# A change to a kernel

A Trainium2 kernel in raw Bass. Each change is traced through the code before it is run; then its result is given, and at the end why.

## The inputs

From the reference program:

~~~python
kernel_name = 'mk_hybrid_d2_jaxref_r8_84f127'
~~~

The reference program's inputs, by name, type and shape:

~~~text
L0_attn_a_x: float32 [2, 1024, 128]
L0_attn_a_x_r: float32 [128]
L0_attn_a_x_w: float32 [128]
L0_attn_a_x_k: float32 [128]
L0_attn_a_x_v: float32 [128]
L0_attn_a_x_a: float32 [128]
L0_attn_a_x_b: float32 [128]
L0_attn_a_x_g: float32 [128]
L0_attn_a_W_r: float32 [128, 128]
L0_attn_a_W_w: float32 [128, 128]
L0_attn_a_W_k: float32 [128, 128]
L0_attn_a_W_v: float32 [128, 128]
L0_attn_a_W_a: float32 [128, 128]
L0_attn_a_W_b: float32 [128, 128]
L0_attn_a_W_g: float32 [128, 128]
L0_attn_a_W_o: float32 [128, 128]
L0_attn_a_b_o: float32 [128]
L0_attn_a_gn_w: float32 [128]
L0_attn_a_gn_b: float32 [128]
L0_attn_b_gamma1: float32 [128]
L0_attn_b_beta1: float32 [128]
L0_attn_b_wq: float32 [128, 16, 8]
L0_attn_b_wk: float32 [128, 16, 8]
L0_attn_b_wv: float32 [128, 16, 8]
L0_attn_b_wo: float32 [16, 8, 128]
L0_attn_b_w1: float32 [128, 512]
L0_attn_b_b1: float32 [512]
L0_attn_b_w2: float32 [512, 128]
L0_attn_b_b2: float32 [128]
L0_ffn_W_router: float32 [128, 4]
L0_ffn_W1: float32 [4, 128, 512]
L0_ffn_b1: float32 [4, 512]
L0_ffn_Wo: float32 [512, 128]
L0_ffn_bo: float32 [128]
L0_ffn_ln_gamma: float32 [128]
L0_ffn_ln_beta: float32 [128]
L1_attn_a_Wq: bfloat16 [1024, 128]
L1_attn_a_bq: bfloat16 [1024]
L1_attn_a_Wk: bfloat16 [1024, 128]
L1_attn_a_bk: bfloat16 [1024]
L1_attn_a_Wv: bfloat16 [1024, 128]
L1_attn_a_bv: bfloat16 [1024]
L1_attn_a_Wo: bfloat16 [128, 1024]
L1_attn_a_bo: bfloat16 [128]
L1_attn_b_in_proj_w: float32 [128, 544]
L1_attn_b_conv_k: float32 [4, 1, 544]
L1_attn_b_conv_b: float32 [544]
L1_attn_b_theta: float32 [1, 1, 32, 8, 1]
L1_attn_b_decay_slopes: float32 [28]
L1_attn_b_anchor_slopes: float32 [4]
L1_attn_b_score_scale: float32 [32]
L1_attn_b_deriv_logits: float32 [3]
L1_attn_b_W_re: float32 [8, 8]
L1_attn_b_W_im: float32 [8, 8]
L1_attn_b_norm_scale: float32 [16]
L1_attn_b_out_proj_w: float32 [256, 128]
L1_ffn_Wq: float32 [128, 2560]
L1_ffn_Wkv: float32 [128, 5120]
L1_ffn_Ws: float32 [128, 40]
L1_ffn_Wd: float32 [128, 40]
L1_ffn_Wo: float32 [64, 640]
~~~

## The kernel

This version passes the check below. Parts that the changes do not touch are left out, as marked.

~~~python
from contextlib import ExitStack, contextmanager
import concourse.bass as bass
import numpy as np
from concourse import mybir
F32 = mybir.dt.float32
BF16 = mybir.dt.bfloat16
ALU = mybir.AluOpType
ACT = mybir.ActivationFunctionType
AX = mybir.AxisListType
P = 128
BATCH = 2
SEQ = 1024
TOKENS = BATCH * SEQ
TILES = TOKENS // P
CHUNK = 512
# ... lines 16 to 18 left out
        self.eng, self.sem, self.n, self.at = eng, sem, 0, 0
# ... lines 20 to 30 left out
        before = self.n
# ... lines 32 to 36 left out
        self.at = 0
class Core:
# ... lines 39 to 41 left out
        sb = lambda name, shape, dt=F32: ctx.enter_context(nc.sbuf_tensor(name, shape, dt))
# ... lines 43 to 45 left out
        self.ident = sb("identity", [P, P])
        self.banks = ctx.enter_context(nc.psum_tensor("banks", [P, 8, CHUNK], F32))
        self.ps = [self.banks[:, i, :] for i in range(8)]
# ... lines 49 to 62 left out
    def col(self, ap, n=P):
        return ap.unsqueeze(2).to_broadcast([P, ap.shape[1], n])
# ... lines 65 to 102 left out
def act_copy_transposed(core, act, dst, full, empty, turn=0):
    for g in range(CHUNKS):
        act.wait_ge(full, turn + g + 1)
        core.nc.scalar.copy(dst[:, g * CHUNK:(g + 1) * CHUNK], core.ps[g % 2][:]).then_inc(empty, 1)
def load_stage(core):
    nc = core.nc
    with ExitStack() as ctx:
        loaded = core.semaphore(ctx, "residual_in")
        block = core.block(ctx)
        @block.sync
        def _(sp):
            sp.dma_start(core.x[:], core.dram["x"].rearrange("b (t p) c -> p (b t) c", p=P)).then_inc(loaded, 16)
            sp.dma_start(core.ident[:], core.dram["identity"]).then_inc(loaded, 16)
# ... lines 116 to 123 left out
def rwkv_stage(core):
    nc, d = core.nc, core.dram
    H, K = 16, 8
    STEPS = 64
# ... lines 128 to 133 left out
    RING = 7
# ... lines 135 to 137 left out
    with ExitStack() as ctx:
        sb = lambda name, shape, dt=F32: ctx.enter_context(nc.sbuf_tensor(tag + name, shape, dt))
        sem = lambda name: core.semaphore(ctx, tag + name)
# ... lines 141 to 206 left out
        block = core.block(ctx)
# ... lines 208 to 216 left out
        def _(pe):
# ... lines 218 to 307 left out
            def apply_borders(m):
# ... lines 309 to 314 left out
                for t in range(4):
                    col = group(m).start + t
# ... lines 317 to 325 left out
            def variances(h):
                for b, c in enumerate(half_of(h)):
                    pe.wait_ge(dev_squared, 2 * h + b + 1)
                    at = 32 * (2 * h + b)
                    mm(core.ps[3][at:at + 32, :], pool2[:, 0, :], dev[:, chunk_of(c)], start=True, stop=True,
                       tile_position=(0, at), skip_group_check=True).then_inc(var_full, 1)
# ... lines 332 to 371 left out
        def _(act):
            def root(c):
                act_tile_rstd(core, act, stat, tiles_of(c), var_ready, rstd_ready, c + 1)
            def copy_tokens(c):
                act.wait_ge(xt_full, c + 1)
                nc.scalar.copy(core.xt[:, chunk_of(c)], core.ps[c]).then_inc(xt_copied, 1)
            func = {"w": (ACT.Sigmoid, -1.0), "k": (ACT.Tanh, 1.0), "g": (ACT.Sigmoid, 1.0)}
            def place(i):
                n = ORDER[i]
                for c in range(CHUNKS):
# ... lines 382 to 391 left out
                    f, scale = func.get(n, (ACT.Copy, 1.0))
                    nc.scalar.activation(dst, src, f, scale=scale).then_inc(proj_ready, 1)
# ... lines 394 to 412 left out
            def copy_state(n, s, b):
# ... lines 414 to 416 left out
                nc.scalar.copy(state[:, s % 2, b * PER:(b + 1) * PER], lot(6 + b, s % 2)).then_inc(x_copied, 1)
# ... lines 418 to 425 left out
            def copy_turned(m):
# ... lines 427 to 429 left out
                nc.scalar.copy(dst, core.ps[m % 2]).then_inc(wide_copied, 1)
# ... lines 431 to 446 left out
        def _(pool):
# ... lines 448 to 453 left out
            g.tensor_copy(state[:, 1, :, K:ROWS], eye[:].unsqueeze(1).to_broadcast([P, COLS, K])).then_inc(pads_clear, 1)
# ... lines 455 to 457 left out
            for q in range(BLOCKS):
                i = q % 2
                pool.wait_ge(kv_ready, q * 4 + 4)
                for s in range(BLOCK):
# ... lines 462 to 472 left out
                    if n:
# ... lines 474 to 477 left out
                        g.tensor_tensor(yr[:, j, :, :, slot].rearrange("p r c -> p c r"), before,
                                        seq["r"][:, :, n:n + 1].to_broadcast([P, COLS, ROWS]), ALU.mult).then_inc(yr_ready, 1)
            pool.wait_ge(x_copied, STEPS * 2 + 2)
            g.tensor_tensor(yr[:, 1, :, :, BLOCK - 1].rearrange("p r c -> p c r"), state[:, 1],
                            seq["r"][:, :, STEPS:STEPS + 1].to_broadcast([P, COLS, ROWS]), ALU.mult).then_inc(yr_ready, 1)
            g.tensor_tensor(core.x[:], core.x[:], core.row(bo[:]), ALU.add).then_inc(bo_added, 1)
            for m in range(6):
                pool.wait_ge(wide_full, m + 1)
                pool.wait_ge(border_ready, m // 2 * 4 + 4)
                g.tensor_tensor(wide[:, group(m)].rearrange("p n (h k) -> p n h k", k=K), borders[:, group(m)].unsqueeze(2).to_broadcast([P, 4, H, K]),
                                head[:].unsqueeze(1).unsqueeze(3).to_broadcast([P, 4, H, K]), ALU.mult).then_inc(fix_ready, 1)
        @block.vector
        def _(dve):
# ... lines 491 to 585 left out
            def widen(m):
                v.tensor_tensor(wide[:, group(m)].rearrange("p n (h k) -> p n h k", k=K), last[:, group(m), K:ROWS].unsqueeze(2).to_broadcast([P, 4, H, K]),
                                head[:].unsqueeze(1).unsqueeze(3).to_broadcast([P, 4, H, K]), ALU.mult).then_inc(wide_ready, 1)
# ... lines 589 to 602 left out
            for m in (6, 7):
                dve.wait_ge(wide_full, m + 1)
                v.tensor_tensor(wide[:, group(m)].rearrange("p n (h k) -> p n h k", k=K), borders[:, group(m)].unsqueeze(2).to_broadcast([P, 4, H, K]),
                                head[:].unsqueeze(1).unsqueeze(3).to_broadcast([P, 4, H, K]), ALU.mult).then_inc(fix_last, 1)
# ... lines 607 to 645 left out
def routed_ffn_stage(core, tag):
    nc, d = core.nc, core.dram
    E, I = 4, 512
# ... lines 649 to 652 left out
    with ExitStack() as ctx:
        sb = lambda name, shape, dt=F32: ctx.enter_context(nc.sbuf_tensor(tag + name, shape, dt))
        sem = lambda name: core.semaphore(ctx, tag + name)
# ... lines 656 to 682 left out
        block = core.block(ctx)
        @block.sync
        def _(sp):
# ... lines 686 to 688 left out
            for part in range(PARTS):
                sp.dma_start(b1[part * GAP:part * GAP + E], d["b1"]).then_inc(b1_in, 16)
# ... lines 691 to 777 left out
        def _(act):
            def copy_tokens(c):
                act.wait_ge(xt_full, c + 1)
                nc.scalar.copy(core.xt[:, chunk_of(c)], xt_ps).then_inc(xt_copied, 1)
            def copy_hot(c):
                act.wait_ge(hot_full, c + 1)
                nc.scalar.copy(hot_t[:, chunk_of(c)], hot_ps[0:ROWS, :]).then_inc(hot_copied, 1)
# ... lines 785 to 815 left out
        def _(dve):
# ... lines 817 to 872 left out
            v.tensor_copy(select[:], core.ident[0:E, 0:E].unsqueeze(2).to_broadcast([E, E, P])).then_inc(select_ready, 1)
# ... lines 874 to 892 left out
def linear_attention_stage(core):
    nc, d = core.nc, core.dram
    H, M, F = 16, 8, 512
# ... lines 896 to 900 left out
    with ExitStack() as ctx:
        sb = lambda name, shape, dt=F32: ctx.enter_context(nc.sbuf_tensor(tag + name, shape, dt))
        sem = lambda name: core.semaphore(ctx, tag + name)
# ... lines 904 to 913 left out
        recip = sb("recip", [P, TILES, H])
# ... lines 915 to 939 left out
        block = core.block(ctx)
        @block.sync
        def _(sp):
            with nc.allow_non_contiguous_dma("a scale and a bias per partition"):
                sp.dma_start(gamma[:], d["la_gamma"].unsqueeze(1)).then_inc(gamma_in, 16)
                sp.dma_start(beta[:], d["la_beta"].unsqueeze(1)).then_inc(gamma_in, 16)
# ... lines 946 to 1087 left out
        def _(act):
            def copy_ln(c):
# ... lines 1090 to 1092 left out
                nc.scalar.activation(core.xt[:, chunk_of(c)], turn_ps, ACT.Identity, bias=beta[:], scale=gamma[:]).then_inc(ln_copied, 1)
            def copy_values(c):
                act.wait_ge(v_full, c + 1)
                nc.scalar.copy(v1[:, span(c), 0:P], v_ps.rearrange("p (t n) -> p t n", n=P)).then_inc(v_ready, 1)
            def copy_att(c):
                act.wait_ge(att_full, c + 1)
                nc.scalar.copy(att_t[:, chunk_of(c)], turn_ps).then_inc(att_copied, 1)
            def copy_ln2(c):
                act.wait_ge(ln2_full, c + 1)
                nc.scalar.activation(core.xt[:, chunk_of(c)], turn_ps, ACT.Identity, bias=beta[:], scale=gamma[:]).then_inc(ln2_copied, 1)
# ... lines 1103 to 1108 left out
            def gelu_out(c):
                for half in range(2):
                    part = y[:, 4 * c + 2 * half:4 * c + 2 * half + 2, :]
                    act.wait_ge(y_ready, 2 * c + half + 1)
                    nc.scalar.activation(part, part, ACT.Gelu).then_inc(y_gelu, 1)
# ... lines 1114 to 1161 left out
        def _(dve):
            v = nc.vector
            step = Chain(dve, dve_step)
            def normalise(i, c, dst, src, ready):
                dve.wait_ge(rstd_ready[i], c + 1)
                for t in tiles_of(c):
                    step.later(v.tensor_scalar(dst[:, t, :], src[:, t, :], moments[i][:, t, 0:1], stat[i][:, 1, t:t + 1], ALU.subtract, ALU.mult))
# ... lines 1169 to 1178 left out
            def mask_sums(b):
# ... lines 1180 to 1182 left out
                step.later(v.tensor_tensor(kv[:, b, 0:P].rearrange("p (h c) -> p h c", c=M), sums_ps[:, 0:P].rearrange("p (h c) -> p h c", c=M),
                                           head[:].unsqueeze(2).to_broadcast([P, H, M]), ALU.mult))
                step(v.tensor_tensor(kv[:, b, P:KV], head[:], sums_ps[:, P:P + 1].to_broadcast([P, H]), ALU.mult))
                dve.sem_inc(sums_ready, 1)
            def divide(c):
                dve.wait_ge(num_full, c + 1)
                step(v.reciprocal(recip[:, span(c)], den_ps[c % 2][:, 0:4 * H].rearrange("p (t h) -> p t h", h=H)))
                v.tensor_tensor(att[:, span(c)].rearrange("p t (h c) -> p t h c", c=M), num_ps[c % 2].rearrange("p (t h c) -> p t h c", h=H, c=M),
                                recip[:, span(c)].unsqueeze(3).to_broadcast([P, 4, H, M]), ALU.mult).then_inc(att_ready, 1)
# ... lines 1192 to 1202 left out
            def add_result(c):
                if c == 0:
                    dve.wait_ge(res_added, CHUNKS)
                for half in range(2):
                    part = slice(4 * c + 2 * half, 4 * c + 2 * half + 2)
                    dve.wait_ge(y_gelu, 2 * c + half + 1)
                    step.later(v.tensor_tensor(core.x[:, part], core.x[:, part], y[:, part], ALU.add))
# ... lines 1210 to 1242 left out
            normalise(2, 2, ln, add1, ln2_ready)
            add_bias(0)
            normalise(2, 3, ln, add1, ln2_ready)
            add_result(0)
            for c in range(1, CHUNKS):
                add_bias(c)
# ... lines 1249 to 1264 stand in the diff
        self.v = sb("v", [P, self.T, 2, 65])
        self.v_hi, self.v_lo = sb("v_hi", [P, 2, self.T, 2, 65], BF16), sb("v_lo", [P, 2, self.T, 2, 65], BF16)
        self.negmax = sb("negmax", [P, 2])
# ... lines 1268 to 1277 stand in the diff
        self.exp_done = sem("exp_done")
# ... lines 1279 to 1286 stand in the diff
        self.v_split_hi = sem("v_split_hi")
        self.v_split = sem("v_split")
# ... lines 1289 to 1295 stand in the diff
        b, t = j // self.T % 2, j % self.T
        if j:
            pe.wait_ge(self.exp_done, 2 * j)
        for half in range(2):
            for h in range(2):
                rows = slice(64 * h, 64 * h + 64)
                ins = self.nc.tensor.matmul(self.core.ps[2 * h + half], self.q[rows, b, t * P:(t + 1) * P],
# ... lines 1303 to 1371 stand in the diff
        sp.wait_ge(ready, 2 * j + 2)
        if j >= 2:
            sp.wait_ge(self.av_done, 2 * (j - 2) + 2)
        sp.dma_start(dst[:, j % 2], src[:, j % 2], transpose=True).then_inc(self.turned[j % 2], 16)
    def dve_max(self, dve, j, h):
# ... lines 1377 to 1389 stand in the diff
        act.wait_ge(self.ones_ready, 1)
        self.nc.scalar.copy(self.v_hi[:, unit % 2], self.v[:]).then_inc(self.v_split_hi, 1)
    def dve_split_values(self, dve, unit):
        dve.wait_ge(self.v_split_hi, unit + 1)
        self.nc.vector.tensor_tensor(self.v_lo[:, unit % 2], self.v[:], self.v_hi[:, unit % 2], ALU.subtract).then_inc(self.v_split, 1)
class TransferStream:
    T = SEQ // P
    LAG = 2
    RING = 3
    BY_PE = 3
    BY_DMA = T - BY_PE
    def __init__(self, core, ctx, tag, sums):
        nc = self.nc = core.nc
        self.core = core
        self.sums = core.ps[sums]
        sb = lambda name, shape, dt=F32: ctx.enter_context(nc.sbuf_tensor(tag + name, shape, dt))
        sem = lambda name: core.semaphore(ctx, tag + name)
        self.q, self.kt = sb("q", [P, 2, SEQ]), sb("k_t", [P, 2, SEQ])
# ... lines 1408 to 1410 left out
        self.p = sb("p", [P, 2, 2, SEQ])
        self.p_hi, self.p_lo = (sb(n, [P, self.RING, 2, self.BY_DMA * P], BF16) for n in ("p_hi", "p_lo"))
        self.t_hi, self.t_lo = (sb(n, [P, self.RING, 2 * self.BY_DMA, P], BF16) for n in ("t_hi", "t_lo"))
# ... lines 1414 to 1416 left out
        self.recip = sb("recip", [P, 2])
# ... lines 1418 to 1421 left out
        self.exp_done = sem("exp_done")
        self.hi_ready = sem("p_hi_ready")
# ... lines 1424 to 1426 left out
        self.av_done = sem("av_done")
# ... lines 1428 to 1437 left out
    def scores(self, pe, j):
        b, t = j // self.T % 2, j % self.T
        if j:
            pe.wait_ge(self.exp_done, 2 * j - 1)
        if j >= 2:
            pe.wait_ge(self.u_copied, j - 1)
        for half in range(2):
            for h in range(2):
                rows = slice(64 * h, 64 * h + 64)
# ... lines 1447 to 1453 left out
    def transpose(self, pe, j):
        pe.wait_ge(self.exp_done, 2 * j + 2)
        for g in range(2 * self.BY_PE):
            h, at = g // self.BY_PE, (self.BY_DMA + g % self.BY_PE) * P
            ins = self.nc.tensor.transpose(self.spent(j)[:, g * P:(g + 1) * P], self.p[:, j % 2, h, at:at + P], self.core.ident[:])
        ins.then_inc(self.u_full, 1)
    def values(self, pe, j):
# ... lines 1461 to 1467 left out
        t_hi, t_lo = self.t_hi[:, j % self.RING], self.t_lo[:, j % self.RING]
        u_hi, u_lo = self.u_hi[:, j % self.RING], self.u_lo[:, j % self.RING]
        for h in range(2):
            at = (j % 2) * 130 + h * 65
            for k in range(self.T):
                n = self.BY_DMA * h + k
                hi, lo = t_hi[:, n % (2 * self.BY_DMA)], t_lo[:, n % (2 * self.BY_DMA)]
                if k >= self.BY_DMA:
                    n = self.BY_PE * h + k - self.BY_DMA
                    hi, lo = u_hi[:, n], u_lo[:, n]
                for i, (p, v) in enumerate(((hi, self.v_hi), (hi, self.v_lo), (lo, self.v_hi))):
                    ins = self.nc.tensor.matmul(self.sums[:, at:at + 65], p, v[:, b, k, h, :],
                                                start=(k == 0 and i == 0), stop=(k == self.T - 1 and i == 2))
        ins.then_inc(self.av_done, 1)
    def act_exp(self, act, j, h):
# ... lines 1483 to 1487 left out
        self.nc.scalar.activation(self.p[:, j % 2, h, :], self.core.banks[:, first:first + 2, :], ACT.Exp,
                                  bias=self.negmax[:, j % 2, h:h + 1]).then_inc(self.exp_done, 1)
    def act_hi(self, act, j, h):
        act.wait_ge(self.exp_done, 2 * j + h + 1)
        if j >= self.RING:
            self.wait_turned(act, j - self.RING)
        self.nc.scalar.copy(self.p_hi[:, j % self.RING, h, :], self.p[:, j % 2, h, 0:self.BY_DMA * P]).then_inc(self.hi_ready, 1)
    def act_copy(self, act, j):
        act.wait_ge(self.u_full, j + 1)
        if j >= self.RING:
            act.wait_ge(self.av_done, j - self.RING + 1)
        self.nc.scalar.copy(self.u[:, j % self.RING].rearrange("p g n -> p (g n)"), self.spent(j)).then_inc(self.u_copied, 1)
    def pool_lo(self, pool, j, h):
        pool.wait_ge(self.hi_ready, 2 * j + h + 1)
        if j >= self.RING:
            self.wait_turned(pool, j - self.RING)
        self.nc.gpsimd.tensor_tensor(self.p_lo[:, j % self.RING, h, :], self.p[:, j % 2, h, 0:self.BY_DMA * P], self.p_hi[:, j % self.RING, h, :],
                                     ALU.subtract).then_inc(self.lo_ready, 1)
    def pool_split(self, pool, j):
        pool.wait_ge(self.u_copied, j + 1)
        if j >= self.RING:
            pool.wait_ge(self.av_done, j - self.RING + 1)
        self.nc.gpsimd.tensor_tensor(self.u_lo[:, j % self.RING], self.u[:, j % self.RING], self.u_hi[:, j % self.RING],
                                     ALU.subtract).then_inc(self.u_split, 1)
    def turn(self, sp, j, part):
        src, dst, ready = ((self.p_hi, self.t_hi, self.hi_ready), (self.p_lo, self.t_lo, self.lo_ready))[part]
        sp.wait_ge(ready, 2 * j + 2)
        if j >= self.RING:
            sp.wait_ge(self.av_done, j - self.RING + 1)
        sp.dma_start(dst[:, j % self.RING], src[:, j % self.RING].rearrange("p h n -> p (h n)"), transpose=True).then_inc(self.turned[j % self.RING], 16)
    def dve_max(self, dve, j, h):
        dve.wait_ge(self.s_full, 2 * j + h + 1)
        if j >= 2:
            dve.wait_ge(self.exp_done, 2 * (j - 2) + h + 1)
# ... lines 1522 to 1524 left out
    def dve_normalise(self, dve, j):
        dve.wait_ge(self.av_done, j + 1)
        at = (j % 2) * 130
        o = self.sums[:, at:at + 130].rearrange("p (h c) -> p h c", h=2)
        self.nc.vector.reciprocal(self.recip[:], o[:, :, 64]).then_inc(self.recip_ready, 1)
        dve.wait_ge(self.recip_ready, j + 1)
        self.nc.vector.tensor_tensor(self.o[:, j // self.T % 2, j % self.T], o[:, :, 0:64], self.core.col(self.recip[:], 64),
                                     ALU.mult).then_inc(self.o_ready, 1)
    def act_split_values(self, act, unit, ready):
        act.wait_ge(*ready)
        act.wait_ge(self.ones_ready, 1)
        if unit >= 2:
            act.wait_ge(self.av_done, (unit - 1) * self.T)
        self.nc.scalar.copy(self.v_hi[:, unit % 2], self.v[:]).then_inc(self.v_split_hi, 1)
    def pool_split_values(self, pool, unit):
        pool.wait_ge(self.v_split_hi, unit + 1)
        self.nc.gpsimd.tensor_tensor(self.v_lo[:, unit % 2], self.v[:], self.v_hi[:, unit % 2], ALU.subtract).then_inc(self.v_split, 1)
def attention_stage(core):
    nc, d = core.nc, core.dram
    PAIRS = 8
    UNITS = PAIRS * BATCH
    tag = "at_"
    with ExitStack() as ctx:
        sb = lambda name, shape, dt=F32: ctx.enter_context(nc.sbuf_tensor(tag + name, shape, dt))
        sem = lambda name: core.semaphore(ctx, tag + name)
# ... lines 1550 to 1555 left out
        rope = sb("rope", [P, 4, SEQ])
        xt_parts = sb("xt_parts", [P, 3, TOKENS], BF16)
        straight, crossed, swapped = (sb(n, [P, 4, CHUNK]) for n in ("straight", "crossed", "swapped"))
        o_t = sb("o_t", [P, SEQ])
        moments, stat = sb("moments", [P, TILES, 8]), sb("stat", [P, 2, TILES])
        rest = sb("rest", [P, 2, CHUNK])
        hs = TransferStream(core, ctx, tag, sums=6)
        STEPS = UNITS * hs.T
        q_in, rope_in, rows_in, widened = sem("q_in"), sem("rope_in"), sem("rows_in"), sem("widened")
        var_ready, rstd_ready, normed = sem("var_ready"), sem("rstd_ready"), sem("normed")
        xt_full, hi_ready, mid_ready, rest_ready, lo_ready = (sem(n) for n in ("xt_full", "hi_ready", "mid_ready", "rest_ready", "lo_ready"))
# ... lines 1567 to 1577 left out
        block = core.block(ctx)
# ... lines 1579 to 1705 left out
        def _(act):
            def root(c):
                act_tile_rstd(core, act, stat, tiles_of(c), var_ready, rstd_ready, c + 1)
            def high_part(c):
                act.wait_ge(xt_full, c + 1)
                nc.scalar.copy(xt_parts[:, 0, chunk_of(c)], core.ps[4 + c]).then_inc(hi_ready, 1)
            def middle_part(c):
                act.wait_ge(rest_ready, c + 1)
                nc.scalar.copy(xt_parts[:, 1, chunk_of(c)], rest[:, c % 2]).then_inc(mid_ready, 1)
# ... lines 1715 to 1726 left out
            def copy_outputs(unit, n):
                act.wait_ge(ot_full, unit * 2 + n + 1)
                nc.scalar.copy(o_t[:, n * CHUNK:(n + 1) * CHUNK], spare).then_inc(ot_ready, 1)
# ... lines 1730 to 1773 left out
        def _(dve):
# ... lines 1775 to 1783 left out
            def rest_of(c):
                dve.wait_ge(hi_ready, c + 1)
                if c >= 2:
                    dve.wait_ge(mid_ready, c - 1)
                v.tensor_tensor(rest[:, c % 2], core.ps[4 + c], xt_parts[:, 0, chunk_of(c)], ALU.subtract).then_inc(rest_ready, 1)
            def low_part(c):
                dve.wait_ge(mid_ready, c + 1)
                v.tensor_tensor(xt_parts[:, 2, chunk_of(c)], rest[:, c % 2], xt_parts[:, 1, chunk_of(c)], ALU.subtract).then_inc(lo_ready, 1)
# ... lines 1792 to 1845 left out
            for j in range(STEPS):
# ... lines 1847 to 1856 left out
                if j >= hs.LAG:
                    hs.dve_normalise(dve, j - hs.LAG)
            for j in range(STEPS - hs.LAG, STEPS):
                hs.dve_normalise(dve, j)
            for n in range(2):
                add_outputs(UNITS - 1, n)
def expert_attention_stage(core, tag):
    nc, d = core.nc, core.dram
    H, E, D, TOP = 8, 5, 64, 3
    PAIRS = H // 2
    UNITS = PAIRS * BATCH
    ED = E * D
    ROWS_OUT = (P, P, ED - 2 * P)
    T = SEQ // P
# ... lines 1871 to 1873 left out
    with ExitStack() as ctx:
        sb = lambda name, shape, dt=F32: ctx.enter_context(nc.sbuf_tensor(tag + name, shape, dt))
        sem = lambda name: core.semaphore(ctx, tag + name)
# ... lines 1877 to 1887 left out
        tok = sb("tok", [P, 2, T, 2, D])
        routed = sb("routed", [P, 2, E, D])
        z = sb("z", [P, TILES, ED])
        z_t = sb("z_t", [P, 3, P])
        hs = HeadStream(core, ctx, tag, sums=5)
        STEPS = UNITS * T
# ... lines 1894 to 1905 left out
        dve_step, pool_step, z_ready = sem("dve_step"), sem("pool_step"), sem("z_ready")
# ... lines 1907 to 1927 left out
        def row_of(tile):
            return tile // T % BATCH * T + tile % T
# ... lines 1930 to 1935 left out
        block = core.block(ctx)
        @block.sync
        def _(sp):
# ... lines 1939 to 1946 left out
            for j in range(STEPS):
                for part in range(2):
                    hs.turn(sp, j, part)
        @block.tensor
        def _(pe):
            def turn_tokens(c):
                pe.wait_ge(normed, c + 1)
                for t in range(4):
                    ins = nc.tensor.transpose(token_bank(c)[:, t * P:(t + 1) * P], core.xn[:, 4 * c + t, :], core.ident[:])
# ... lines 1956 to 1974 left out
            def project(n, out):
                tile, kind, h = kind_of(n)
                at = row_of(tile) * P
                nc.tensor.matmul(out[:, 0:ED], core.xt[:, at:at + P], w[:, kind * H + tile // (T * BATCH) * 2 + h, :],
                                 start=True, stop=True).then_inc(proj_full, 1)
            def turn(unit, m, out):
                pe.wait_ge(tok_ready, unit * T + 4 * (m // 2 + 1))
                for t in range(4):
                    ins = nc.tensor.transpose(out[:, t * P:(t + 1) * P], tok[:, m % 2, 4 * (m // 2) + t].rearrange("p h c -> p (h c)"),
                                              core.ident[:])
                ins.then_inc(qk_full, 1)
            def turn_out(k, tile):
                pe.wait_ge(z_ready, STEPS - 2 * T + tile + 1)
# ... lines 1988 to 1991 left out
                for i, n in enumerate(ROWS_OUT):
                    ins = nc.tensor.transpose(last_ps[0:n, i * P:(i + 1) * P], z[:, tile, i * P:i * P + n], core.ident[:])
# ... lines 1994 to 2019 left out
            for j in range(STEPS):
# ... lines 2021 to 2028 left out
                finishing = done_in(t) if unit + 1 == UNITS else ()
                if j == STEPS - T:
                    pe.wait_ge(product_ready, first(STEPS) // 2)
                if j + 1 < STEPS:
                    if t in (3, 7) and unit + 1 < UNITS:
                        pe.wait_ge(qk_ready, (unit + 1) * 4 + t // 4 * 2 + 2)
# ... lines 2035 to 2045 stand in the diff
                for k, tile in finishing[0:1]:
                    project_out(k, tile)
                if turning:
                    pe.wait_ge(hs.exp_done, 2 * j + 3)
                    for i in range(2):
                        turn(unit + 1, t // 4 * 2 + i, core.ps[i])
# ... lines 2052 to 2064 left out
        def _(act):
            def copy_tokens(c):
                act.wait_ge(xt_full, c + 1)
                nc.scalar.copy(core.xt[:, c * CHUNK:(c + 1) * CHUNK], token_bank(c)).then_inc(xt_copied, 1)
# ... lines 2069 to 2089 left out
            def place(unit, m, src):
                chunk = slice((m // 2) * CHUNK, (m // 2 + 1) * CHUNK)
                act.wait_ge(qk_full, unit * 4 + m + 1)
                nc.scalar.activation((hs.kt if m % 2 else hs.q)[:, unit % 2, chunk], src, ACT.Copy,
                                     scale=1.0 if m % 2 else float(D) ** -0.5).then_inc(qk_ready, 1)
            def place_out(k):
                act.wait_ge(zt_full, k + 1)
                if k:
                    act.wait_ge(y_full, k)
                nc.scalar.copy(z_t[:, 0:2].rearrange("p j c -> p (j c)"), last_ps[:, 0:2 * P])
                n = ROWS_OUT[2]
# ... lines 2101 to 2107 stand in the diff
            hs.act_split_values(act, 0, (v_ready, T))
            for j in range(STEPS):
# ... lines 2110 to 2121 stand in the diff
                    hs.act_split_values(act, unit, (v_ready, (unit + 1) * T))
                if not last:
                    hs.act_exp(act, j + 1, 1)
                    hs.act_hi(act, j + 1, 1)
                if t in (2, 6) and unit + 1 < UNITS:
                    for i in range(2):
                        place(unit + 1, t // 4 * 2 + i, core.ps[i])
# ... lines 2129 to 2134 left out
        def _(pool):
            g = nc.gpsimd
            hs.fill(pool)
            step = Chain(pool, pool_step)
            for e in range(E):
                ins = g.memset(mask[:, :, :, :, e], float(E - 1 - e))
            ins.then_inc(counts_clear, 1)
            def route(j):
                unit, t = j // T, j % T
                tile = unit % BATCH * T + t
# ... lines 2145 to 2151 stand in the diff
                    step(g.tensor_tensor(z[:, tile, :], one, two, ALU.add))
                else:
                    step(g.tensor_tensor(z[:, tile, :], z[:, tile, :], one, ALU.add))
                    step(g.tensor_tensor(z[:, tile, :], z[:, tile, :], two, ALU.add))
                pool.sem_inc(z_ready, 1)
            for j in range(STEPS):
                unit, t = j // T, j % T
# ... lines 2159 to 2164 left out
        def _(dve):
# ... lines 2166 to 2169 left out
            def normalise(c):
                dve.wait_ge(rstd_ready, c + 1)
                for t in range(4 * c, 4 * c + 4):
                    ins = v.tensor_scalar(core.xn[:, t, :], core.x[:, t, :], moments[:, t, 0:1], stat[:, 1, t:t + 1], ALU.subtract, ALU.mult)
# ... lines 2174 to 2176 left out
            def part(t, pairs, tiles):
                return t[:, pairs[0]:pairs[-1] + 1, :, 2 * tiles[0]:2 * tiles[-1] + 2].rearrange("p r w n e -> p (r w) n e")
            def choose(pairs, tiles, experts):
                own, count, behind = part(gate, pairs, tiles), part(mask, pairs, tiles), tight(lost, pairs, tiles)
                beat = [tight(beats[e], pairs, tiles) for e in range(E - 1)]
                for e in experts:
                    step.later(v.tensor_tensor(beat[e], own[:, :, :, e:e + 1].to_broadcast([P, *own.shape[1:3], E - 1 - e]), own[:, :, :, e + 1:E],
# ... lines 2184 to 2189 left out
            def keep(pairs, tiles):
                own, count, behind = part(gate, pairs, tiles), part(mask, pairs, tiles), tight(lost, pairs, tiles)
                step(v.tensor_tensor(count[:, :, :, 0:E - 1], count[:, :, :, 0:E - 1], behind, ALU.subtract))
# ... lines 2193 to 2195 left out
            def apply_gates(n, bank):
# ... lines 2197 to 2201 left out
                v.tensor_tensor(qk_product[:, tile % 2, kind] if kind < 2 else v_product[:, tile % 2],
                                core.banks[:, bank:bank + 2, 0:ED].rearrange("p h (c e) -> p h c e", e=E),
                                gate[:, tile // (T * BATCH), 1 if kind == 0 else 0, row:row + 2, :].unsqueeze(2).to_broadcast([P, 2, D, E]),
                                ALU.mult).then_inc(product_ready, 1)
            def sum_values(tile):
# ... lines 2207 to 2209 left out
                v.tensor_reduce(hs.v[:, tile % T, :, 0:D], v_product[:, tile % 2], AX.X, ALU.add).then_inc(v_ready, 1)
# ... lines 2211 to 2258 left out
            for j in range(STEPS):
# ... lines 2260 to 2269 left out
                    hs.dve_max(dve, j + 1, 1)
                for k, tile in finishing[0:1]:
                    add_out(k, tile)
                beside(1)
                if t == 0 and unit:
                    hs.dve_split_values(dve, unit)
                if j + T < TOTAL:
# ... lines 2277 to 2283 stand in the diff
                    add_out(k, tile)
                if j < E - 1:
# ... lines 2286 to 2292 stand in the diff
def ssm_stage(core):
    nc, d = core.nc, core.dram
    K, H = 32, 8
    TAPS = 4
    BLOCKS = 2
    UNITS = BLOCKS * BATCH
# ... lines 2299 to 2303 left out
    with ExitStack() as ctx:
        sb = lambda name, shape, dt=F32: ctx.enter_context(nc.sbuf_tensor(tag + name, shape, dt))
        sem = lambda name: core.semaphore(ctx, tag + name)
        w_in, taps = sb("w_in", [P, 4 * P + K]), sb("taps", [P, TAPS, 4 * P + K])
        w_tap = sb("w_tap", [P, TAPS, 4 * P + K])
        xt_pad = sb("xt_pad", [P, BATCH, SEQ + TAPS])
        bias, bias_s = sb("bias", [P, 4]), sb("bias_s", [P, 1])
        theta, turn_bias = sb("theta", [P, BLOCKS]), sb("turn_bias", [P, BLOCKS])
        scale, scaled_bias = sb("scale", [P, 1]), sb("scaled_bias", [P, 1])
# ... lines 2313 to 2320 left out
        ones, turns = sb("ones", [P, SEQ]), sb("turns", [P, SEQ])
        angle = [sb(f"angle{i}", [P, SEQ]) for i in range(2)]
        value = [sb(f"value{i}", [P, SEQ]) for i in range(2)]
        poly = [sb(f"poly{i}", [P, SEQ]) for i in range(3)]
        cos = [sb(f"cos{n}", [P, SEQ]) for n in range(UNITS)]
        sin = [sb(f"sin{n}", [P, SEQ]) for n in range(UNITS)]
        num = [[sb(f"num{n}{i}", [P, SEQ]) for i in range(2)] for n in range(UNITS)]
        gate = [sb(f"gate{n}", [P, SEQ]) for n in range(UNITS)]
# ... lines 2329 to 2352 left out
        rows = lambda c: slice(K * c, K * (c + 1))
        CONSTS = 15
        block = core.block(ctx)
        @block.sync
        def _(sp):
# ... lines 2358 to 2362 left out
            pairs = ((slopes[:, 0:1], d["ss_slopes"]), (logits[:], d["ss_logits"].partition_broadcast(P)),
                     (theta[:], d["ss_theta"].rearrange("j p -> p j")), (bias[:], d["ss_bias"].rearrange("m p -> p m")),
                     (bias_s[:], d["ss_bias_s"]), (scale[:], d["ss_scale"]), (dist[:], d["ss_dist"]),
# ... lines 2366 to 2374 left out
        def _(pe):
            mm = nc.tensor.matmul
            def turn_tokens(c):
# ... lines 2378 to 2380 left out
                for t in range(4):
                    ins = nc.tensor.transpose(core.ps[4 + c % 2][:, t * P:(t + 1) * P], core.xn[:, 4 * c + t, :], core.ident[:])
# ... lines 2383 to 2388 left out
            def value_half(n, half):
# ... lines 2390 to 2398 left out
                convolve(core.ps[2 * (n % 2) + half], slice(at, at + P), c).then_inc(value_full, 1)
            def scores():
                pe.wait_ge(w_ready, 2)
                pe.wait_ge(xt_copied, CHUNKS)
                for k in range(TAPS):
                    for c in range(CHUNKS):
                        at = (c % 2) * CHUNK + k
                        ins = mm(score_ps[rows(c), :], w_tap[:, k, SCORES:SCORES + K], xt_pad[:, c // 2, at:at + CHUNK],
                                 start=(k == 0), stop=(k == TAPS - 1), tile_position=(0, K * c), skip_group_check=True)
                ins.then_inc(score_full, 1)
            def gates(n):
# ... lines 2410 to 2416 left out
                for half in range(2):
                    ins = convolve(core.ps[2 * (n % 2) + half], slice(at, at + P), 2 * batch_of(n) + half)
# ... lines 2419 to 2433 left out
            def power(n):
# ... lines 2435 to 2438 left out
                for i, square in enumerate((cos[n], sin[n])):
                    for half in range(2):
                        c = 2 * b + half
                        mm(power_ps[rows(c), :], gather[:, j, :], square[:, half * CHUNK:(half + 1) * CHUNK],
                           start=(j == 0 and i == 0), stop=False, tile_position=(0, K * c), skip_group_check=True)
            def finish_power(b):
                if b == 0:
                    pe.wait_ge(den2_ready, 1)
                for c in range(2 * b, 2 * b + 2):
                    ins = mm(power_ps[rows(c), :], eps_eye[rows(c), :], den2[rows(c), :], start=False, stop=True,
                             tile_position=(K * c, K * c), skip_group_check=True)
# ... lines 2450 to 2526 left out
        def _(act):
            a = nc.scalar
            def copy_tokens(c):
                act.wait_ge(xt_full, c + 1)
                at = TAPS - 1 + (c % 2) * CHUNK
                a.copy(xt_pad[:, c // 2, at:at + CHUNK], core.ps[4 + c % 2][:]).then_inc(xt_copied, 1)
            def keep_value(n):
# ... lines 2534 to 2540 left out
                a.activation(angle[n % 2][:], pair(n % 2), ACT.Identity, bias=turn_bias[:, j:j + 1],
                             scale=theta[:, j:j + 1]).then_inc(angle_ready, 1)
                a.activation(value[n % 2][:], pair(n % 2), ACT.Identity, bias=bias[:, j:j + 1]).then_inc(value_kept, 1)
            def line(n):
# ... lines 2545 to 2549 left out
                a.activation(poly[n % 3][:], value[n % 2][:], ACT.Identity, bias=mix[:, 1:2], scale=mix[:, 5:6]).then_inc(line_done, 1)
            def waves(n):
                act.wait_ge(reduced, n + 1)
                a.activation(sin[n][:], angle[n % 2][:], ACT.Sin)
                a.activation(cos[n][:], angle[n % 2][:], ACT.Sin, scale=0.5).then_inc(half_ready, 1)
                act.wait_ge(half_ready, n + 1)
                a.activation(cos[n][:], cos[n][:], ACT.Square, scale=float(np.sqrt(2.0))).then_inc(waves_ready, 1)
# ... lines 2557 to 2567 left out
            def root(b):
                act.wait_ge(power_inv, b + 1)
                part = slice(2 * K * b, 2 * K * (b + 1))
                a.activation(factor[part, :], factor[part, :], ACT.Sqrt).then_inc(factor_ready, 1)
# ... lines 2572 to 2589 left out
            a.activation(score[:], score_ps, ACT.Identity, bias=scaled_bias[:], scale=scale[:]).then_inc(score_ready, 1)
# ... lines 2591 to 2596 left out
            a.copy(carry[:], carry_ps[:, 0:1]).then_inc(carry_ready, 1)
# ... lines 2598 to 2651 left out
        def _(dve):
# ... lines 2653 to 2687 left out
            def invert(b):
                dve.wait_ge(power_full, b + 1)
                part = slice(2 * K * b, 2 * K * (b + 1))
                v.reciprocal(factor[part, :], power_ps[part, :]).then_inc(power_inv, 1)
# ... lines 2692 to 2703 left out
            def apply_last_factors(half):
                part = slice(half * CHUNK, (half + 1) * CHUNK)
# ... lines 2706 to 2802 left out
        core = Core(nc, dram, ctx)
# ... lines 2804 to 2863 left out
    at = _np.arange(SEQ, dtype=_np.float32)
# ... lines 2865 to 2895 left out
~~~

## The check

Each version is built for the chip and then run in the instruction-level simulator with its race detector on. The run must end, and the outputs must be finite and agree with the reference within bounds. A version can fail by a data race, a semaphore race, a deadlock, NaN or inf, wrong values, a read of memory that it has not written, or a refusal by the build. The simulator fills memory that was never written with NaN and refuses most reads of bytes that still belong to an earlier tile.

## Change 1, to the kernel above

~~~diff
--- before.py
+++ after.py
@@ -1249,16 +1249,11 @@
                 add_result(c)
 class HeadStream:
     T = SEQ // P
-    KEPT = CHUNK // P
-    TURNED = 2 * T - KEPT
-    WIDTH = (CHUNK, SEQ)
-    START = (0, CHUNK)
-    HOME = 4
+    TURNED = 2 * T
     def __init__(self, core, ctx, tag, sums):
         nc = self.nc = core.nc
         self.core = core
         self.sums = core.ps[sums]
-        self.home = core.ps[self.HOME]
         sb = lambda name, shape, dt=F32: ctx.enter_context(nc.sbuf_tensor(tag + name, shape, dt))
         sem = lambda name: core.semaphore(ctx, tag + name)
         self.q, self.kt = sb("q", [P, 2, SEQ]), sb("k_t", [P, 2, SEQ])
@@ -1268,10 +1263,8 @@
         self.p = sb("p", [P, 2, 2, SEQ])
         self.p_hi, self.p_lo = (sb(n, [P, 2, self.TURNED * P], BF16) for n in ("p_hi", "p_lo"))
         self.t_hi, self.t_lo = (sb(n, [P, 2, self.TURNED, P], BF16) for n in ("t_hi", "t_lo"))
-        self.r_hi, self.r_lo = (sb(n, [P, 2, CHUNK], BF16) for n in ("r_hi", "r_lo"))
-        self.minus = sb("minus", [P, P], BF16)
         self.recip = sb("recip", [P, 2])
-        self.o = sb("o", [P, 2, self.T, 2, 64])
+        self.o = sb("o", [P, self.T, 2, 64])
         self.ones_ready = sem("ones_ready")
         self.s_full = sem("s_full")
         self.max_ready = sem("max_ready")
@@ -1279,8 +1272,6 @@
         self.hi_ready = sem("p_hi_ready")
         self.lo_ready = sem("p_lo_ready")
         self.turned = [sem(f"turned{i}") for i in range(2)]
-        self.r_turned, self.r_copied = sem("r_turned"), sem("r_copied")
-        self.minus_ready, self.r_full, self.r_split = sem("minus_ready"), sem("r_full"), sem("r_split")
         self.av_done = sem("av_done")
         self.recip_ready = sem("recip_ready")
         self.o_ready = sem("o_ready")
@@ -1289,7 +1280,7 @@
     def wait_turned(self, eng, j):
         eng.wait_ge(self.turned[j % 2], 32 * (j // 2 + 1))
     def part(self, t, j, h):
-        return t[:, j % 2, self.START[h]:self.START[h] + self.WIDTH[h]]
+        return t[:, j % 2, h * SEQ:(h + 1) * SEQ]
     def fill(self, pool):
         self.nc.gpsimd.memset(self.v[:, :, :, 64:65], 1.0).then_inc(self.ones_ready, 1)
     def scores(self, pe, j):
@@ -1303,69 +1294,37 @@
                                             self.kt[rows, b, half * CHUNK:(half + 1) * CHUNK], start=True, stop=True)
                 if half:
                     ins.then_inc(self.s_full, 1)
-    def transpose(self, pe, j):
-        pe.wait_ge(self.exp_done, 2 * j + 1)
-        if j:
-            pe.wait_ge(self.r_split, j)
-        for k in range(self.KEPT):
-            at = CHUNK + k * P
-            ins = self.nc.tensor.matmul(self.home[:, k * P:(k + 1) * P], self.p[:, j % 2, 0, at:at + P], self.core.ident[:],
-                                        start=k == 0, stop=k == self.KEPT - 1, is_transpose=True)
-        ins.then_inc(self.r_turned, 1)
-    def subtract(self, pe, j):
-        if j == 0:
-            pe.wait_ge(self.minus_ready, 1)
-        pe.wait_ge(self.r_copied, j + 1)
-        self.nc.tensor.matmul(self.home, self.minus[:], self.r_hi[:, j % 2], start=False, stop=True, skip_group_check=True).then_inc(self.r_full, 1)
     def values(self, pe, j, h):
         b = j // self.T % 2
         self.wait_turned(pe, j)
         if h == 0:
-            pe.wait_ge(self.r_split, j + 1)
             if j:
                 pe.wait_ge(self.o_ready, j)
             if j % self.T == 0:
                 pe.wait_ge(self.v_split, j // self.T + 1)
         at = (j % 2) * 130 + h * 65
         for k in range(self.T):
-            if h == 0 and k >= self.KEPT:
-                block = slice((k - self.KEPT) * P, (k - self.KEPT + 1) * P)
-                hi, lo = self.r_hi[:, j % 2, block], self.r_lo[:, j % 2, block]
-            else:
-                n = self.START[h] // P + k
-                hi, lo = self.t_hi[:, j % 2, n], self.t_lo[:, j % 2, n]
+            hi, lo = self.t_hi[:, j % 2, self.T * h + k], self.t_lo[:, j % 2, self.T * h + k]
             for i, (p, v) in enumerate(((hi, self.v_hi), (hi, self.v_lo), (lo, self.v_hi))):
                 ins = self.nc.tensor.matmul(self.sums[:, at:at + 65], p, v[:, b, k, h, :],
                                             start=(k == 0 and i == 0), stop=(k == self.T - 1 and i == 2))
         ins.then_inc(self.av_done, 1)
-    def act_minus(self, act):
-        self.nc.scalar.activation(self.minus[:], self.core.ident[:], ACT.Copy, scale=-1.0).then_inc(self.minus_ready, 1)
     def act_exp(self, act, j, h):
         act.wait_ge(self.max_ready, 2 * j + h + 1)
         if j >= 2:
             act.wait_ge(self.lo_ready, 2 * (j - 2) + h + 1)
-            if h == 0:
-                act.wait_ge(self.r_turned, j - 1)
         self.nc.scalar.activation(self.p[:, j % 2, h, :], self.core.banks[:, 2 * h:2 * h + 2, :], ACT.Exp,
                                   bias=self.negmax[:, h:h + 1]).then_inc(self.exp_done, 1)
     def act_hi(self, act, j, h):
         act.wait_ge(self.exp_done, 2 * j + h + 1)
         if j >= 2:
             self.wait_turned(act, j - 2)
-        self.nc.scalar.copy(self.part(self.p_hi, j, h), self.p[:, j % 2, h, 0:self.WIDTH[h]]).then_inc(self.hi_ready, 1)
-    def act_copy(self, act, j):
-        act.wait_ge(self.r_turned, j + 1)
-        if j >= 2:
-            act.wait_ge(self.av_done, 2 * (j - 2) + 1)
-        self.nc.scalar.copy(self.r_hi[:, j % 2], self.home).then_inc(self.r_copied, 1)
-    def act_rest(self, act, j):
-        act.wait_ge(self.r_full, j + 1)
-        self.nc.scalar.copy(self.r_lo[:, j % 2], self.home).then_inc(self.r_split, 1)
+        self.nc.scalar.copy(self.part(self.p_hi, j, h), self.p[:, j % 2, h]).then_inc(self.hi_ready, 1)
     def pool_lo(self, pool, j, h):
         pool.wait_ge(self.hi_ready, 2 * j + h + 1)
         if j >= 2:
             self.wait_turned(pool, j - 2)
-        self.nc.gpsimd.tensor_tensor(self.part(self.p_lo, j, h), self.p[:, j % 2, h, 0:self.WIDTH[h]], self.part(self.p_hi, j, h),
+        self.nc.gpsimd.tensor_tensor(self.part(self.p_lo, j, h), self.p[:, j % 2, h], self.part(self.p_hi, j, h),
                                      ALU.subtract).then_inc(self.lo_ready, 1)
     def turn(self, sp, j, part):
         src, dst, ready = ((self.p_hi, self.t_hi, self.hi_ready), (self.p_lo, self.t_lo, self.lo_ready))[part]
@@ -1377,13 +1336,15 @@
         dve.wait_ge(self.s_full, 2 * j + h + 1)
         self.nc.vector.tensor_reduce(self.negmax[:, h:h + 1], self.core.banks[:, 2 * h:2 * h + 2, :], AX.XY, ALU.max,
                                      negate=True).then_inc(self.max_ready, 1)
-    def dve_normalise(self, dve, j):
+    def dve_normalise(self, dve, j, routed):
         dve.wait_ge(self.av_done, 2 * j + 2)
         at = (j % 2) * 130
         o = self.sums[:, at:at + 130].rearrange("p (h c) -> p h c", h=2)
         self.nc.vector.reciprocal(self.recip[:], o[:, :, 64]).then_inc(self.recip_ready, 1)
         dve.wait_ge(self.recip_ready, j + 1)
-        self.nc.vector.tensor_tensor(self.o[:, j // self.T % 2, j % self.T], o[:, :, 0:64], self.core.col(self.recip[:], 64),
+        if j >= self.T:
+            dve.wait_ge(routed, j - self.T + 1)
+        self.nc.vector.tensor_tensor(self.o[:, j % self.T], o[:, :, 0:64], self.core.col(self.recip[:], 64),
                                      ALU.mult).then_inc(self.o_ready, 1)
     def act_split_values(self, act, unit, ready):
         act.wait_ge(*ready)
@@ -2035,11 +1996,9 @@
                     hs.scores(pe, j + 1)
                 if unit + 1 == UNITS and t > 2:
                     project_out(*done_in(t - 1)[1])
-                hs.transpose(pe, j)
                 for k, tile in finishing[0:1]:
                     turn_out(k, tile)
                 beside(0)
-                hs.subtract(pe, j)
                 if j:
                     hs.values(pe, j - 1, 0)
                 beside(1)
@@ -2101,7 +2060,6 @@
                 nc.scalar.copy(z_t[0:n, 2], last_ps[0:n, 2 * P:3 * P]).then_inc(zt_ready, 1)
             for m in range(4):
                 place(0, m, core.ps[4 + m])
-            hs.act_minus(act)
             for h in range(2):
                 hs.act_exp(act, 0, h)
                 hs.act_hi(act, 0, h)
@@ -2110,12 +2068,10 @@
                 unit, t = j // T, j % T
                 last = j + 1 == STEPS
                 finishing = done_in(t) if unit + 1 == UNITS else ()
-                hs.act_copy(act, j)
                 if not last:
                     hs.act_exp(act, j + 1, 0)
                 for k, tile in finishing[0:1]:
                     place_out(k)
-                hs.act_rest(act, j)
                 if not last:
                     hs.act_hi(act, j + 1, 0)
                 if t == 0 and unit:
@@ -2145,7 +2101,7 @@
                 pool.wait_ge(hs.o_ready, j + 1)
                 if j in (0, T, 2 * T):
                     pool.wait_ge(mask_ready, j // T + 1)
-                step(g.tensor_tensor(routed[:], hs.o[:, unit % BATCH, t].unsqueeze(2).to_broadcast([P, 2, E, D]),
+                step(g.tensor_tensor(routed[:], hs.o[:, t].unsqueeze(2).to_broadcast([P, 2, E, D]),
                                      mask[:, unit // BATCH, 1, 2 * tile:2 * tile + 2, :].unsqueeze(3).to_broadcast([P, 2, E, D]), ALU.mult))
                 one, two = (routed[:, h].rearrange("p e c -> p (e c)") for h in range(2))
                 if unit < BATCH:
@@ -2277,7 +2233,7 @@
                     sum_values(j + T)
                 beside(2)
                 if j:
-                    hs.dve_normalise(dve, j - 1)
+                    hs.dve_normalise(dve, j - 1, z_ready)
                 if j + LEAD < TOTAL:
                     sum_tile(j + LEAD)
                 for k, tile in finishing[1:2]:
@@ -2286,7 +2242,7 @@
                     choose(range(1, PAIRS), range(2 * T), (j,))
                 elif j == E - 1:
                     keep(range(1, PAIRS), range(2 * T))
-            hs.dve_normalise(dve, STEPS - 1)
+            hs.dve_normalise(dve, STEPS - 1, z_ready)
             for t in (T, T + 1):
                 for k, tile in done_in(t):
                     add_out(k, tile)
~~~

### Trace

1. The hunks in order.
- HeadStream constants: `KEPT`, `WIDTH`, `START` and `HOME` go, `TURNED` goes from 12 to 16, and `self.home` (bank 4) goes.
- Buffers: `r_hi`, `r_lo` and `minus` go. `o` shrinks from `[P, 2, T, 2, 64]` to `[P, T, 2, 64]`.
- Semaphores: `r_turned`, `r_copied`, `minus_ready`, `r_full` and `r_split` go.
- `part` becomes `h * SEQ:(h + 1) * SEQ`.
- Methods: `transpose`, `subtract`, `act_minus`, `act_copy` and `act_rest` go. `values` reads `t_hi`/`t_lo` at `T * h + k`, and `act_exp` loses its `r_turned` wait. `act_hi` and `pool_lo` take all of `p[:, j % 2, h]`.
- `dve_normalise` gains `routed`, waits on it from j = 8, and writes `o[:, j % T]`.
- Expert stage: the PE and ACT calls go, `route` reads `hs.o[:, t]`, and DVE passes `z_ready`.

2. Space, per partition. `p_hi` and `p_lo` each grow by 2 × 512 × 2 = 2048 bytes, 4096 together. `t_hi` and `t_lo` each grow by 2 × 4 × 128 × 2 = 2048 bytes, 4096 together. Removed: `r_hi` and `r_lo` 4096 together, `minus` 256, `o` 8192 − 4096 = 4096. The net is 8192 − 8448 = −256 bytes, so nothing grows.

3. Are the operands legal? `sp.dma_start(dst[:, j % 2], src[:, j % 2], transpose=True)` now moves bf16 [128, 2048] into [128, 16, 128]. It is issued from SP, the dtype is 2 bytes, the partitions are a multiple of 16, and the destination is SBUF. The Trainium skill's DMA page allows that. The row starts, 4096 bytes apart inside each tensor, keep 32-byte steps. Both transposes of every step go through one queue, so its two-stream corruption warning is not met. `act_hi` and `pool_lo` have SBUF operands of 1024 columns on both sides, and GpSimd touches no PSUM.

4. Is the transposed index right? `part` writes head h at columns 1024h to 1024h + 1023. Block n of the transposed result comes from columns 128n to 128n + 127. For h = 0, k = 0, n = 0; for h = 0, k = 7, n = 7; for h = 1, k = 0, n = 8; for h = 1, k = 7, n = 15. `values` reads `T * h + k` beside `v[:, b, k, h, :]`, the same key block k. All 16 blocks are written, hi and lo alike.

5. Reuse of `p`. `act_exp(j, h)` overwrites `p[:, j % 2, h]`. The readers for j − 2 are `act_hi` and `pool_lo`; PE no longer reads it. The wait `lo_ready >= 2 * (j - 2) + h + 1` covers Pool. At j = 2, h = 0 the value is 1, which is `pool_lo(0, 0)`, and that waited on `hi_ready >= 1`, so the copy is complete too. At j = 63, h = 1 it is 124, `pool_lo(61, 1)`. The dropped `r_turned` wait guarded only a read that no longer exists.

6. Reuse of `p_hi` and `p_lo`. Both writers call `wait_turned(j - 2)`. For j = 2 that is `turned[0] >= 32`, both DMAs of j = 0 at their full count. Could increments of step 2 fill the count early? `turn(2, ·)` needs `hi_ready >= 6`, and `act_hi(2, 0)` must first pass that same 32. No mixture can occur.

7. Reuse of `t_hi` and `t_lo`. `turn(j)` waits `av_done >= 2 * (j - 2) + 2`. With `av_done` raised once per head, j = 2 needs 2, both heads of step 0. PE reads of j come after `wait_turned(pe, j)` at the top of `values`. Dropping `r_split` takes away no guard on these bytes.

8. Did a removed wait also protect `v_hi`? `act_split_values(unit)` overwrites `v_hi[:, unit % 2]` with no `av_done` wait of its own, and the removed `act_copy` had one. Take unit 2: it runs on ACT at j = 16, and the old reader is `values(7, 1)`, `av_done` 16. In that trip `act_hi(17, 0)` comes first and waits for `turned` of step 15. `turn(15)` was issued only after `av_done >= 28`, and 28 exceeds 16. At unit 7, j = 56, `turn(55)` needs 108 against the required 2 × 47 + 2 = 96. The read of `v_hi` is ordered through SP. `v_lo` is written by DVE, which has waited in `dve_normalise` for a later `av_done`.

9. Sums bank 5. `values(j, 0)` waits `o_ready >= j`, so DVE has left the bank from step j − 1. `dve_normalise(j)` waits `av_done >= 2j + 2`. Head 0 finishes its group before head 1 issues `start`, so clearing the bank's bits harms no open sum. At the start, `place(0, 1, core.ps[5])` on ACT reads this bank. `values(0, 0)` needs `turned`, hence `hi_ready`, which ACT raises after `exp_done` of step 0. Exp follows the place calls on ACT's strict FIFO, so PE arrives later. Bank 4 loses its stream user, and nothing is left reading `home` in the printed lines.

10. Score banks. Did `r_copied` or `r_split` hold PE off banks 0 to 3? `scores(j)` has `exp_done >= 2 * j`, covering both heads of j − 1. The turning into `core.ps[i]` waits `exp_done >= 2 * j + 3`, which is exp(j + 1, 0). In the next trip, t = 3 or 7, `qk_ready` is awaited before the scores. All of these stand unchanged. The guards at lines 1988 to 1991 and in `beside` are left out; no printed line there names a removed semaphore.

11. The halved `o`. `dve_normalise(8)` writes slot 0, which `route(0)` reads. The new wait is `z_ready >= 1`. `route` ends with `pool.sem_inc(z_ready, 1)` after chained steps. Does the increment prove the read of `o` finished? Chain's body is left out. On independent grounds, `normalise(j)` needs `av_done`, `turned` and `lo_ready` of step j, so Pool has passed `pool_lo(j, 1)`. The `routed` multiply is also followed by `step` operations that read `routed`, and the chain must wait for it. At j = 16 the wait is 9, `route(8)`; at j = 63 it is 56, `route(55)`. Slot (j % 8) equals `t` in `route`, and `unit % BATCH` only told apart slots that are now time-shared.

12. Can that wait close a cycle? `route(0)` needs `o_ready >= 1` and `mask_ready >= 1`; `route(8)` needs `mask_ready >= 2`; `route(16)` needs 3. The last mask work on DVE is `keep` at trip j = 4. The first new wait is in DVE trip 9, for `route(0)`, whose needs DVE met earlier. The wait for `route(8)` comes in trip 17 and for `route(16)` in trip 25, both after trip 4. Pool's exact trip (lines 2159 to 2164) is not printed. A route lag of eight steps would be needed to block, while `turn_out` in the last unit already calls for recent routes. Only Pool raises `z_ready`, in order, so no increment race arises.

13. ACT progress without the removed calls. `act_exp(1, 0)` waits `max_ready` 3, from scores(1), which needs `exp_done` 2, raised in the preamble. `act_hi(j + 1, 0)` waits `turned` of j − 1, which needs `av_done` of j − 3, issued by PE in trip j − 2. The dependence always points backwards. In the last trip only `place_out` and the tail remain.

14. Names. `dve_normalise` takes `routed` at both HeadStream calls; TransferStream keeps its own two-argument form. `z_ready` is defined in the stage before the block. No printed use of `KEPT`, `HOME`, `WIDTH` or `START` remains.

15. Weighing. No fault was found. The riskiest new access is the write of `self.o[:, j % self.T]` over a slot that Pool read eight steps before, closed by `dve.wait_ge(routed, j - self.T + 1)`. Next is the `v_hi` overwrite, closed through `self.wait_turned(act, j - 2)` and SP's `av_done` wait. The remaining doubt is in left-out lines. The forecast is that the version passes.

Verdict before the run: it passes the check (chance of passing: 91 in 100).

### Result

The version passed the check. It also gave the right result on a Trainium2 chip.

## Why change 1 passed

A near version was refused by the build:

~~~text
AssertionError: ran out of SBUF while allocating tensor g0_o (dt.float32[128, 2, 8, 2, 64]); need 8192B, have 7352B (base=221992, top=229344)
  line 2764, in program: expert_attention_stage(core, "g0_")
  line 1851, in expert_attention_stage: hs = HeadStream(core, ctx, tag, sums=5)
  line 1267, in __init__: self.o = sb("o", [P, 2, self.T, 2, 64])
  line 1257, in <lambda>: sb = lambda name, shape, dt=F32: ctx.enter_context(nc.sbuf_tensor(tag + name, shape, dt))
~~~

From that version to this one:

~~~diff
--- before.py
+++ after.py
@@ -1265,5 +1265,5 @@
         self.t_hi, self.t_lo = (sb(n, [P, 2, self.TURNED, P], BF16) for n in ("t_hi", "t_lo"))
         self.recip = sb("recip", [P, 2])
-        self.o = sb("o", [P, 2, self.T, 2, 64])
+        self.o = sb("o", [P, self.T, 2, 64])
         self.ones_ready = sem("ones_ready")
         self.s_full = sem("s_full")
@@ -1337,5 +1337,5 @@
         self.nc.vector.tensor_reduce(self.negmax[:, h:h + 1], self.core.banks[:, 2 * h:2 * h + 2, :], AX.XY, ALU.max,
                                      negate=True).then_inc(self.max_ready, 1)
-    def dve_normalise(self, dve, j):
+    def dve_normalise(self, dve, j, routed):
         dve.wait_ge(self.av_done, 2 * j + 2)
         at = (j % 2) * 130
@@ -1343,5 +1343,7 @@
         self.nc.vector.reciprocal(self.recip[:], o[:, :, 64]).then_inc(self.recip_ready, 1)
         dve.wait_ge(self.recip_ready, j + 1)
-        self.nc.vector.tensor_tensor(self.o[:, j // self.T % 2, j % self.T], o[:, :, 0:64], self.core.col(self.recip[:], 64),
+        if j >= self.T:
+            dve.wait_ge(routed, j - self.T + 1)
+        self.nc.vector.tensor_tensor(self.o[:, j % self.T], o[:, :, 0:64], self.core.col(self.recip[:], 64),
                                      ALU.mult).then_inc(self.o_ready, 1)
     def act_split_values(self, act, unit, ready):
@@ -2100,5 +2102,5 @@
                 if j in (0, T, 2 * T):
                     pool.wait_ge(mask_ready, j // T + 1)
-                step(g.tensor_tensor(routed[:], hs.o[:, unit % BATCH, t].unsqueeze(2).to_broadcast([P, 2, E, D]),
+                step(g.tensor_tensor(routed[:], hs.o[:, t].unsqueeze(2).to_broadcast([P, 2, E, D]),
                                      mask[:, unit // BATCH, 1, 2 * tile:2 * tile + 2, :].unsqueeze(3).to_broadcast([P, 2, E, D]), ALU.mult))
                 one, two = (routed[:, h].rearrange("p e c -> p (e c)") for h in range(2))
@@ -2232,5 +2234,5 @@
                 beside(2)
                 if j:
-                    hs.dve_normalise(dve, j - 1)
+                    hs.dve_normalise(dve, j - 1, z_ready)
                 if j + LEAD < TOTAL:
                     sum_tile(j + LEAD)
@@ -2241,5 +2243,5 @@
                 elif j == E - 1:
                     keep(range(1, PAIRS), range(2 * T))
-            hs.dve_normalise(dve, STEPS - 1)
+            hs.dve_normalise(dve, STEPS - 1, z_ready)
             for t in (T, T + 1):
                 for k, tile in done_in(t):
~~~

The change widens `p_hi`, `p_lo`, `t_hi` and `t_lo` by 2048 bytes each per partition, 8192 in all. Dropping `r_hi`, `r_lo` and `minus` gives back 4352, a net growth of 3840 bytes. The near version kept `self.o = sb("o", [P, 2, self.T, 2, 64])`, 8192 bytes. The message gives 7352 free, 840 too few, and names exactly `g0_o`. The printed `self.o = sb("o", [P, self.T, 2, 64])` needs 4096 and leaves about 3,200, against about 3,000 after `o` in the kernel before the change. The rule that decides this, the allocator's limit, comes from the message.

Halving `o` creates the second risk. Step 8 writes the slot that `route(0)` reads, with only eight slots. `dve.wait_ge(routed, j - self.T + 1)` holds DVE until `z_ready` is 1. `route` raises it with `pool.sem_inc(z_ready, 1)` after its `step` calls, whose `Chain` body is not printed. The near run never got this far, so it shows nothing about this wait; a version with the small `o` and no wait is not run.

The removed `act_copy` also held an `av_done` wait ahead of the `v_hi` overwrite. `self.wait_turned(act, j - 2)` in `act_hi`, which the change keeps, still orders the overwrite: before unit 2 the DMAs of step 15 must have landed, and they were issued after `av_done` 28, above the 16 needed.

The trace in hindsight. Step 2 decided the space question: +8192 − 8448 = −256 bytes, and the message's figures give the same difference, 3256 left against 3000. Step 11 named the riskiest reuse and its wait, step 8 the `v_hi` order. Step 11 leaned on the left-out `Chain` body, step 12 on the left-out Pool trip and unprinted increments of `mask_ready`, and steps 9 and 10 on `beside` and other left-out lines. The result settles that these close in the run made, that no wait cycle forms, and that the wider transpose builds and gives right values on the chip. It does not show how much slack each wait had.

To carry over. When a change widens some buffers and pays by halving another, add up the net bytes against the space left, then check that the halved buffer's writer waits for the reader one full turn of slots back.
